# Frequency-domain block mixing with soft shrinkage on 64 x 64 token images

A Trainium2 kernel in raw Bass, and a series of changes to it. Each change is traced through the code, then its result is given.

The kernel transforms each of two images along width and height with matmuls, mixes channels in eight blocks per frequency with a two-layer network and soft shrinkage, and transforms back. A middle phase works on sums and differences of the two images over ten items, two for each of five mode groups, and a last phase mixes the modes twice more. `order()` lists every unit of tensor-engine work, and `Plan` gives each one a place in a ring of four two-bank PSUM slots and its counts for the vector and scalar engines, which evacuate the slots. The tensor, scalar and vector engines walk this one list. The semaphores `filled`, `vec_emptied` and `act_emptied` order the slots, while counters such as `y_joined`, `s_joined` and `updated` order the SBUF buffers that the engines and DMAs share.

## The inputs

The reference program's inputs, by name, type and shape:

~~~text
x: float32 [2, 64, 64, 384]
L0_conv_w1: float32 [2, 8, 48, 48]
L0_conv_b1: float32 [2, 8, 48]
L0_conv_w2: float32 [2, 8, 48, 48]
L0_conv_b2: float32 [2, 8, 48]
L1_conv_w1: float32 [2, 8, 48, 48]
L1_conv_b1: float32 [2, 8, 48]
L1_conv_w2: float32 [2, 8, 48, 48]
L1_conv_b2: float32 [2, 8, 48]
L2_conv_w1: float32 [8, 48, 48, 2]
L2_conv_b1: float32 [8, 48, 2]
L2_conv_w2: float32 [8, 48, 48, 2]
L2_conv_b2: float32 [8, 48, 2]
L3_conv_w1: float32 [2, 8, 48, 48]
L3_conv_b1: float32 [2, 8, 48]
L3_conv_w2: float32 [2, 8, 48, 48]
L3_conv_b2: float32 [2, 8, 48]
~~~

## The kernel

This version passes the check below. Parts that the changes do not touch are left out, as marked.

~~~python
import numpy as np
B, H, W, C = 2, 64, 64, 384
NB = 8
BS = C // NB
P = 128
NT = C // P
HP = H // 2
KW = W // 2 + 1
Q = 64
TOK = H * W
MODES = KW * H
BANK = 512
UNIT = 2 * BANK
UNITS = 4
HALF = 64
ROWS = HALF + BS
PAIRS = NB // 2
LAMBDA = 0.01
S1_BANK = 3
S1_UNITS = -(-HP // (2 * S1_BANK))
T1_UNITS = -(-KW // 2)
GROUPS = [7, 7, 7, 6, 6]
STEPS = PAIRS * len(GROUPS)
STEP_COLS = 2 * H * max(GROUPS)
INV_UNITS = 4
HP_UNIT = HP // INV_UNITS
ITEMS = 2 * len(GROUPS)
A_SLOTS = 7
C_SLOTS, R_SLOTS = 9, 4
L3_LAG = 2
G_SLOTS, SPLIT_SLOTS, OUT_SLOTS = 6, 3, 4
PREP_OPERANDS, PREP_STEPS = 6, 18
def step_of(n):
    q = n // PAIRS
    return q, n % PAIRS, sum(GROUPS[:q]), GROUPS[q]
def inverse_banks(u):
    return 2 * u + 1, (2 * u + 2) % (2 * INV_UNITS)
def bank_modes(m):
    return [0, KW - 1, 1, 2, 3] if m == 0 else list(range(4 * m, 4 * m + 4))
def ahead(o, key, of):
    o.remove(key)
    o.insert(o.index(of), key)
def order():
    o = []
    for i in range(B):
        o += [("S1", i, u, t) for u in range(S1_UNITS) for t in range(NT)]
        if i == 0:
            o += [("PR",)]
        o += [("T1", i, v) for v in range(T1_UNITS)]
        for n in range(STEPS + 4):
            if n < STEPS:
                o += [("S2", i, n)]
            if n >= 4:
                o += [("TA", i, n - 4)]
            if 0 <= n - 1 < STEPS:
                o += [("S3", i, n - 1)]
            if 0 <= n - 2 < STEPS:
                o += [("S4", i, n - 2)]
        o += inverse_order(i)
        ahead(o, ("5A", i, 0, 0), ("TA", i, STEPS - 2))
        ahead(o, ("5A", i, 0, 1), ("TA", i, STEPS - 1))
    o += [("CF", 0, h) for h in range(2)]
    for z in range(ITEMS + 2):
        if z < ITEMS:
            o += [("H1", z, 0), ("H1", z, 1)]
        if z < ITEMS:
            if z + 1 < ITEMS:
                o += [("CF", z + 1, 0)]
            o += [("H2", z, 0)]
        if z >= 2:
            o += [("CI", z - 2, 0)]
        if z < ITEMS:
            o += [("H1", z, 2), ("H1", z, 3)]
            if z + 1 < ITEMS:
                o += [("CF", z + 1, 1)]
        if z >= 2:
            o += [("CI", z - 2, 1)]
        if z < ITEMS:
            o += [("H2", z, 1)]
    for i in range(B):
        for n in range(STEPS + L3_LAG + 1):
            if n < STEPS:
                o += [("3L2", i, n)]
            if 0 <= n - L3_LAG < STEPS:
                o += [("3L3", i, n - L3_LAG)]
            if n < STEPS:
                o += [("4L2", i, n)]
            if 0 <= n - L3_LAG < STEPS:
                o += [("4L3", i, n - L3_LAG)]
            if 0 <= n - L3_LAG - 1 < STEPS:
                o += [("TC", i, n - L3_LAG - 1)]
        o += last_inverse_order(i)
        ahead(o, ("5C", i, 0, 0), ("TC", i, STEPS - 2))
        ahead(o, ("5C", i, 0, 1), ("TC", i, STEPS - 1))
    return o
def inverse_order(i):
    def s(stage, t):
        return [(stage, i, t, u) for u in range(INV_UNITS)]
    def interleaved(t):
        return [key for pair in zip(s("6A", t), s("2A", t + 1)) for key in pair]
    return s("5A", 0) + s("5A", 1) + s("2A", 0) + s("5A", 2) + interleaved(0) + interleaved(1) + s("6A", 2)
def last_inverse_order(i):
    o = [("5C", i, t, u) for t in range(2) for u in range(INV_UNITS)]
    for n in range(NT * INV_UNITS + 2):
        if n < NT * INV_UNITS:
            o += [("2C", i, n // INV_UNITS, n % INV_UNITS)]
        if n >= 2:
            o += [("6C", i, (n - 2) // INV_UNITS, (n - 2) % INV_UNITS)]
        if n == INV_UNITS - 1:
            o += [("5C", i, 2, u) for u in range(INV_UNITS)]
    return o
class Plan:
    VECTOR = {"PR", "TA", "2C"}
    SCALAR = {"S2", "S3", "H1", "3L2", "3L3", "TC"}
    def __init__(self):
        self.order = order()
        self.unit = {key: n for n, key in enumerate(self.order)}
        self.vec, self.act, v, a = {}, {}, 0, 0
        for key in self.order:
            lone = key[0] == "T1" and key[2] == T1_UNITS - 1 or key[0] == "CI" and key[2] == 1
            if key[0] not in self.SCALAR and not (key[0] == "S1" and key[2] == S1_UNITS - 1):
                v += 1
                self.vec[key] = v
            if key[0] not in self.VECTOR and not lone:
                a += 1
                self.act[key] = a
def constants():
    def cos(a, n):
        return np.cos(2 * np.pi * (a % n) / n).round(17) + 0.0
    def sin(a, n):
        a = a % n
        s = np.sin(2 * np.pi * a / n)
        return np.where((2 * a) % n == 0, 0.0, s)
# ... lines 134 to 165 left out
    for b in range(NB):
        lo = HALF * (b % 2)
        fwd_c[:, :, b // 2, lo:lo + BS] = 64 * cas[:, b * BS:(b + 1) * BS].reshape(NT, P, BS)
        inv_c[b // 2, lo:lo + BS] = cas[b * BS:(b + 1) * BS] / (B * H * W * C / 32)
    parts = {"identity": np.eye(P), "dft_w": dft_w, "dft_h": dft_h, "inv_h": inv_h, "inv_h_flip": inv_h_flip,
             "inv_w": inv_w, "inv_w_flip": inv_w_flip}
    parts = {n: a.reshape(P, -1).astype(np.float32) for n, a in parts.items()}
    return (parts, fwd_c.transpose(1, 0, 2, 3).reshape(P, -1).astype(np.float32),
            inv_c.transpose(1, 0, 2).reshape(ROWS, -1).astype(np.float32))
W3, W4 = 2 * PAIRS * ROWS, NB * 2 * HALF
FWD, INV, V3, V4 = NT * PAIRS * ROWS, PAIRS * C, 2 * PAIRS * ROWS, NB * HALF
def build(nc, x, consts, fwd_c_dram, inv_c_dram, conv_w3, conv_w4, conv_bias, l1_w3, l1_bias, l1_q, l1_e, l1_t,
# ... lines 178 to 183 left out
    ALU = mybir.AluOpType
    ACT = mybir.ActivationFunctionType
    plan = Plan()
    ctx = ExitStack()
    with ctx:
        def sb(name, n):
            return ctx.enter_context(nc.sbuf_tensor(name, [P, n], F32))
        def sem(name):
            return ctx.enter_context(nc.semaphore(name))
        def dram(name, shape):
            return nc.dram_tensor(name, shape, F32, kind="Internal").ap()
# ... lines 195 to 201 left out
        RX = sb("RX", NT * HP * P)
        ra_at = nc.sbuf_base
        RA = sb("RA", (A_SLOTS + 4) * STEP_COLS)
        rb_at = nc.sbuf_base
        RB = sb("RB", KW * PAIRS * ROWS)
        RD = sb("RD", KW * C)
        RW = sb("RW", W3 + W4 + NB)
        const = sb("const", consts.shape[1])
        inv_w_parts = ctx.enter_context(nc.sbuf_tensor("inv_w_parts", [P, 2, P], F32R))
        folds = sb("folds", 2 * H)
        small = sb("small", 2 + NB)
        def cst(name):
            at, n = const_at[name]
            return const[:, at:at + n]
# ... lines 216 to 218 left out
        X = RX[:, :].rearrange("p (h c) -> p h c", c=C)
        def A(t):
            n = P * KW
            return RD[:, t * n:(t + 1) * n].rearrange("p (r k) -> p r k", k=KW)
        def padded(k):
            a = RB[:, k * PAIRS * ROWS:(k + 1) * PAIRS * ROWS]
            return bass.AP(a.tensor, a.offset, [list(a.ap[0]), [ROWS, PAIRS], [HALF, 2], [1, BS]])
        Bpair = RB[:, :].rearrange("p (k g r) -> p k g r", g=PAIRS, r=ROWS)
        D = RD[:, :].rearrange("p (k c) -> p k c", c=C)
        def E(t):
            n = P * HP
            return RB[:, t % 2 * n:(t % 2 + 1) * n].rearrange("p (r h) -> p r h", h=HP)
        def G(t, v):
            at = 2 * P * HP + (INV_UNITS * t + v) % G_SLOTS * UNIT
            return RB[:, at:at + UNIT]
        assert 2 * P * HP + G_SLOTS * UNIT <= KW * PAIRS * ROWS
        def ra(slot, cols):
            return RA[:, slot * STEP_COLS:slot * STEP_COLS + cols]
        def modes_a(i, n):
            return ra((i * STEPS + n) % A_SLOTS, 2 * H * step_of(n)[3])
        def shrunk(slot, nk):
            return ra(A_SLOTS + slot, 2 * H * nk)
        def hidden(slot):
            return ra(A_SLOTS + 2 + slot, STEP_COLS)
        def modes_c(i, n):
            at = (i * STEPS + n + 6) % C_SLOTS * STEP_COLS
            return RX[:, at:at + 2 * H * step_of(n)[3]]
        def update_c(i, n):
            at = (C_SLOTS + (i * STEPS + n) % R_SLOTS) * STEP_COLS
            return RX[:, at:at + 2 * H * step_of(n)[3]]
        assert (C_SLOTS + R_SLOTS) * STEP_COLS <= NT * HP * P
        AN = [RA[:, t * MODES:(t + 1) * MODES] for t in range(NT)]
# ... lines 251 to 255 left out
        def split(t, v):
            return split_g[(INV_UNITS * t + v) % SPLIT_SLOTS]
        def out_slot(i, t, v):
            at = 2 * P * HP + ((i * NT + t) * INV_UNITS + v) % OUT_SLOTS * UNIT
            return RB[:, at:at + UNIT]
# ... lines 261 to 266 left out
        N = STEP_COLS // 2
        def y(q, s):
            at = (q % 2 * 4 + s) * NT * N
            return RX[:, at:at + NT * N].rearrange("p (t n) -> p t n", t=NT)[:, :, 0:H * GROUPS[q]]
        def in_region(region, at, sizes):
            views = []
            for n in sizes:
                views.append(region[:, at:at + n])
                at += n
            return views
# ... lines 277 to 283 left out
        def by_pair(a):
            return a.rearrange("p (g n) -> p g n", n=N)
# ... lines 286 to 299 left out
        psum = ctx.enter_context(nc.psum_tensor("psum", [P, UNITS * UNIT], F32))
        def unit(key):
            at = plan.unit[key] % UNITS * UNIT
            return psum[:, at:at + UNIT]
        def banks(key):
            return unit(key).rearrange("p (a n) -> p a n", a=2)
# ... lines 306 to 335 left out
        def wait_filled(eng, key):
            eng.wait_ge(filled, plan.unit[key] + 1)
        def wait_emptied(eng, key):
            if key in plan.vec:
                eng.wait_ge(vec_emptied, plan.vec[key])
            if key in plan.act:
                eng.wait_ge(act_emptied, plan.act[key])
        def a_stores(i, n):
            s = i * STEPS + n
            return sum(32 + 16 * (m % STEPS % PAIRS == 0) for m in range(s % A_SLOTS, s + 1, A_SLOTS))
        def wait_modes_stored(eng, i, n):
            eng.wait_ge(modes_stored[(i * STEPS + n) % A_SLOTS], a_stores(i, n))
        def wait_all_modes_stored(eng, i):
            for n in range(STEPS - A_SLOTS, STEPS):
                wait_modes_stored(eng, i, n)
        def updates_a(i, n):
            return i * STEPS + n + 1
# ... lines 353 to 371 left out
        def wait_updated_c(eng, *key):
            eng.wait_ge(updated, c_count[key])
        def edge_of(n):
            q, _, k0, nk = step_of(n)
            return 0 if q == 0 else nk - 1 if q == len(GROUPS) - 1 else None
        block = ctx.enter_context(nc.Block())
        @block.sync
        def _(sp):
            sp.dma_start(const[:, :], consts).then_inc(consts_loaded, 16)
            def load_x(i, u):
                h = slice(2 * S1_BANK * u, min(HP, 2 * S1_BANK * (u + 1)))
                sp.dma_start(X[:, h], x[i].rearrange("(h p) c -> p h c", p=P)[:, h]).then_inc(x_loaded[u], 16)
# ... lines 384 to 388 left out
            def mirror(i, q):
                nk, k0 = GROUPS[q], sum(GROUPS[:q])
                for g in range(PAIRS):
                    wait_modes_stored(sp, i, q * PAIRS + g)
                dst = mirrored[i, :, k0 * H:(k0 + nk) * H].rearrange("c (k h) -> k c h", h=H)
                sp.dma_start(dst, spectrum[i, C:0:-1, k0:k0 + nk, 1].rearrange("c k h -> k c h")
                             ).then_inc(mirrored_stored[q], 16)
            def load_y(q):
                nk, k0 = GROUPS[q], sum(GROUPS[:q])
                sp.wait_ge(mirrored_stored[q], 16 * B)
                for i in range(B):
                    for t in range(NT):
                        sp.dma_start(y(q, 2 * i)[:, t].rearrange("p (k h) -> p k h", h=H),
                                     spectrum[i, t * P:(t + 1) * P, k0:k0 + nk, 0]).then_inc(y_loaded[q % 2], 16)
                    sp.dma_start(y(q, 2 * i + 1), mirrored[i, :, k0 * H:(k0 + nk) * H].rearrange("(t p) n -> p t n", p=P)
                                 ).then_inc(y_loaded[q % 2], 16)
            def load_an(z):
                q, b = z // 2, z % 2
                n0, n = sum(GROUPS[:q]) * H, GROUPS[q] * H
                src = flipped[b].rearrange("(g s c) n -> s c g n", s=2, c=BS)
                for s in range(2):
                    sp.dma_start(an[b][s * HALF:s * HALF + BS, :, 0:n], src[s, :, :, n0:n0 + n]
                                 ).then_inc(an_loaded[b], 16)
            def load_conv(n):
                a = conv_at[n]
                sp.dma_start(a[:, 0:W3], conv_w3[n]).then_inc(conv_loaded[n], 16)
                sp.dma_start(a[0:ROWS, W3:W3 + W4], conv_w4[n]).then_inc(conv_loaded[n], 16)
                sp.dma_start(a[0:ROWS, W3 + W4:], conv_bias[n]).then_inc(conv_loaded[n], 16)
# ... lines 417 to 435 left out
            for z in range(ITEMS - 2):
                wait_filled(sp, ("H1", z, PAIRS - 1))
                load_an(z + 2)
                if z % 2 == 1 and z // 2 + 2 < len(GROUPS):
                    load_y(z // 2 + 2)
            def load_step(i, n):
                q, g, k0, nk = step_of(n)
                s = i * STEPS + n
                if s == 3:
                    wait_filled(sp, ("CF", ITEMS - 1, 1))
                if s >= C_SLOTS:
                    wait_filled(sp, ("TC", (s - C_SLOTS) // STEPS, (s - C_SLOTS) % STEPS))
                dst = modes_c(i, n).rearrange("p (k a h) -> p k a h", a=2, h=H)
                for b in range(2):
# ... lines 450 to 469 left out
        def _(pool):
# ... lines 471 to 490 left out
            for z in range(ITEMS):
                q, b = z // 2, z % 2
                n0, n = sum(GROUPS[:q]) * H, GROUPS[q] * H
                wait_emptied(pool, ("CI", z, 0))
                wait_emptied(pool, ("CI", z, 1))
                dst = update[b, 0:C, n0:n0 + n].rearrange("(t p) n -> p t n", p=P)
                pool.dma_start(dst, result[b][:, :, 0:n]).then_inc(result_stored[b], 16)
# ... lines 498 to 515 left out
        def _(pe):
            def take(key):
                at = plan.unit[key]
                if at >= UNITS:
                    wait_emptied(pe, plan.order[at - UNITS])
                return unit(key)
            def s1(i, u, t):
                key = ("S1", i, u, t)
                if t == 0:
                    pe.wait_ge(x_loaded[u], 16 * (i + 1))
                bank = take(key)
                n = 4 * KW
# ... lines 528 to 532 left out
            def prep_product():
                bank = take(("PR",))
                pe.wait_ge(prep_step, PREP_OPERANDS)
                for b in range(NB):
                    mm = nc.tensor.matmul(bank[0:ROWS, b * BS:(b + 1) * BS], prep["q"][0:BS, b * ROWS:(b + 1) * ROWS],
                                          prep["e"][0:BS, b * BS:(b + 1) * BS], start=True, stop=True)
                mm.then_inc(filled, 1)
            def t1(i, v):
                key = ("T1", i, v)
                if v == 0:
                    for t in range(NT):
                        for u in (S1_UNITS - 2, S1_UNITS - 1):
                            wait_emptied(pe, ("S1", i, u, t))
                bank = take(key)
                for k in range(2 * v, min(2 * v + 2, KW)):
# ... lines 548 to 551 left out
            def s2(i, n):
# ... lines 553 to 555 left out
                if g == 0:
                    last = (k0 + nk - 1) // 2
                    for v in (last - 1, last):
                        wait_emptied(pe, ("T1", i, v))
                for k in range(nk):
                    mm = nc.tensor.matmul(bank[0:ROWS, k * P:(k + 1) * P], Bpair[:, k0 + k, g], dft_h,
                                          start=True, stop=True)
                mm.then_inc(filled, 1)
            def mix_first(key, layer, n, src):
# ... lines 565 to 567 left out
                for a in range(2):
                    for b in range(2):
                        rows = slice(b * HALF, b * HALF + BS)
                        dst = bank[0:ROWS, b * BANK:b * BANK + nk * H].rearrange("p (k h) -> p k h", h=H)
                        mm = nc.tensor.matmul(dst, w3[layer][rows, a, g], src[rows, :, a], start=a == 0, stop=a == 1)
                mm.then_inc(filled, 1)
            def mix_second(key, layer, n, slot, first):
                _, g, _, nk = step_of(n)
                bank = take(key)
                wait_emptied(pe, first)
                for a in range(2):
                    for b in range(2):
# ... lines 580 to 584 left out
            def turn(key, n, src):
                nk = step_of(n)[3]
                bank = take(key)
                for k in range(nk):
                    mm = nc.tensor.transpose(bank[:, k * P:k * P + ROWS], src[0:ROWS, k * P:(k + 1) * P],
                                             identity[0:ROWS, 0:ROWS])
                mm.then_inc(filled, 1)
            def s5(key, matrix, turned):
                _, i, t, u = key
                if t == 0:
                    modes = [k for m in inverse_banks(u) for k in bank_modes(m)]
                    n = max(n for n in range(STEPS) if step_of(n)[1] == PAIRS - 1 and step_of(n)[2] <= max(modes))
                    wait_emptied(pe, (turned, i, n))
                bank = take(key)
                for half, m in enumerate(inverse_banks(u)):
                    at = half * BANK
                    for k in bank_modes(m):
# ... lines 602 to 606 left out
            def t2(key, s5_stage):
                _, i, t, v = key
                if v == 0:
                    for u in range(INV_UNITS):
                        wait_emptied(pe, (s5_stage, i, t, u))
                bank = take(key)
                for k in range(HP_UNIT):
                    mm = nc.tensor.transpose(bank[:, k * P:(k + 1) * P], E(t)[:, :, v * HP_UNIT + k], identity)
                mm.then_inc(filled, 1)
            def s6a(key):
                _, i, t, v = key
                bank = take(key)
                wait_emptied(pe, ("2A", i, t, v))
                n = 2 * KW
                for k in range(HP_UNIT):
# ... lines 622 to 625 left out
            def s6c(key):
                _, i, t, v = key
                bank = take(key)
                wait_emptied(pe, ("2C", i, t, v))
                for half in range(2):
                    cols = slice(half * BANK, (half + 1) * BANK)
                    for n, (matrix, g) in enumerate(((0, 0), (1, 0), (0, 1))):
                        mm = nc.tensor.matmul(bank[:, cols], inv_w_parts[:, matrix], split(t, v)[g][:, cols],
                                              start=n == 0, stop=n == 2)
                mm.then_inc(filled, 1)
            def cf(z, h):
                key, q, b = ("CF", z, h), z // 2, z % 2
                n = GROUPS[q] * H
                bank = take(key)
                pe.wait_ge(y_joined, 2 * q + b + 1)
                for half in range(2):
                    for t in range(NT):
# ... lines 643 to 645 left out
            def h1(z, g):
                key, q, b = ("H1", z, g), z // 2, z % 2
                n = GROUPS[q] * H
                if g == 0:
                    pe.wait_ge(an_loaded[b], 32 * (q + 1))
                wait_emptied(pe, ("CF", z, g // 2))
                bank = take(key)
                for s, src in enumerate((kf[b], an[b])):
                    for r in range(2):
                        rows = slice(r * HALF, r * HALF + BS)
                        mm = nc.tensor.matmul(bank[0:ROWS, r * BANK:r * BANK + n], v3_view[rows, s, g],
                                              src[rows, g, 0:n], start=s == 0, stop=s == 1)
                mm.then_inc(filled, 1)
            def h2(z, h):
                key, q = ("H2", z, h), z // 2
                n = GROUPS[q] * H
                wait_emptied(pe, ("H1", z, 2 * h + 1))
                bank = take(key)
                for half in range(2):
                    for r in range(2):
                        mm = nc.tensor.matmul(bank[r * HALF:(r + 1) * HALF, half * BANK:half * BANK + n],
                                              v4_view[0:ROWS, 2 * (2 * h + half) + r],
                                              hidden(half)[0:ROWS, r * N:r * N + n], start=True, stop=True)
                mm.then_inc(filled, 1)
            def ci(z, h):
                key, q, b = ("CI", z, h), z // 2, z % 2
                n = GROUPS[q] * H
                bank = take(key)
                pe.wait_ge(s_joined, 3 * q + b + 2)
                for half, t in enumerate(((0, 1), (2,))[h]):
                    for g in range(PAIRS):
                        mm = nc.tensor.matmul(bank[:, half * BANK:half * BANK + n],
                                              inv_c_view[0:ROWS, g, t * P:(t + 1) * P], s_sum[b][0:ROWS, g, 0:n],
                                              start=g == 0, stop=g == PAIRS - 1)
                mm.then_inc(filled, 1)
            pe.wait_ge(consts_loaded, 16)
            pe.wait_ge(pads_zeroed, PAIRS)
            for key in plan.order:
                stage = key[0]
                if stage == "S1":
                    s1(*key[1:])
                elif stage == "PR":
                    prep_product()
                elif stage == "T1":
                    t1(*key[1:])
                elif stage == "S2":
                    s2(*key[1:])
                elif stage == "S3":
                    _, i, n = key
                    wait_emptied(pe, ("S2", i, n))
                    if i == 0 and n == 0:
                        pe.wait_ge(conv_signed, 3)
                    mix_first(key, 0, n, modes_a(i, n))
                elif stage == "S4":
                    _, i, n = key
                    mix_second(key, 0, n, n % 2, ("S3", i, n))
                elif stage == "TA":
                    _, i, n = key
                    pe.wait_ge(updated, updates_a(i, n))
                    turn(key, n, modes_a(i, n))
                elif stage == "5A":
                    s5(key, cst("inv_h_flip"), "TA")
                elif stage == "2A":
                    t2(key, "5A")
                elif stage == "6A":
                    s6a(key)
                elif stage == "CF":
                    if key == ("CF", 0, 0):
                        pe.wait_ge(mix_loaded, 64)
                    cf(*key[1:])
                elif stage == "H1":
                    h1(*key[1:])
                elif stage == "H2":
                    h2(*key[1:])
                elif stage == "CI":
                    ci(*key[1:])
                elif stage == "3L2":
                    _, i, n = key
                    if i == 0 and n == 0:
                        pe.wait_ge(conv_signed, 7)
                    wait_updated_c(pe, "J", i, n)
                    mix_first(key, 1, n, modes_c(i, n))
                elif stage == "4L2":
                    _, i, n = key
                    mix_second(key, 1, n, 0, ("3L2", i, n))
                elif stage == "3L3":
                    _, i, n = key
                    wait_updated_c(pe, "L2", i, n)
                    mix_first(key, 2, n, modes_c(i, n))
                elif stage == "4L3":
                    _, i, n = key
                    mix_second(key, 2, n, 1, ("3L3", i, n))
                elif stage == "TC":
                    _, i, n = key
                    wait_updated_c(pe, "L3", i, n)
                    turn(key, n, modes_c(i, n))
                elif stage == "5C":
                    s5(key, cst("inv_h"), "TC")
                elif stage == "2C":
                    t2(key, "5C")
                elif stage == "6C":
                    if key == ("6C", 0, 0, 0):
                        pe.wait_ge(consts_split, 2)
                    s6c(key)
        def s1_views(key, half):
            _, i, u, t = key
            h0 = 2 * S1_BANK * u + half * S1_BANK
            nh = min(S1_BANK, HP - h0)
            dst = A(t).rearrange("p (a h) k -> p h a k", h=HP)[:, h0:h0 + nh]
            src = banks(key)[:, half, 0:nh * 4 * KW].rearrange("p (h a k) -> p h a k", a=4, k=KW)
            return dst, src
        def t1_views(key, half):
            k = 2 * key[2] + half
            return padded(k), banks(key)[:, half, 0:C].rearrange("p (g b c) -> p g b c", b=2, c=BS)
        def turn_views(key):
            _, i, n = key
            _, g, k0, nk = step_of(n)
            src = unit(key)[:, 0:nk * P].rearrange("p (k b c) -> p k b c", b=2, c=HALF)[:, :, :, 0:BS]
            dst = D[:, k0:k0 + nk, 2 * g * BS:2 * (g + 1) * BS].rearrange("p k (b c) -> p k b c", b=2)
            return dst, src
        def s5_views(key, half):
            _, i, t, u = key
            m = inverse_banks(u)[half]
            dst = E(t).rearrange("p (j q) h -> p q j h", j=2)[:, 8 * m:8 * m + 8]
            return dst, banks(key)[:, half].rearrange("p (q j h) -> p q j h", j=2, h=HP)
        def s6a_views(key, half):
            _, i, t, v = key
            n = HP_UNIT
            h0 = 2 * HP_UNIT * v + half * n
            dst = AN[t].rearrange("p (w h) -> p w h", h=H)[:, :, h0:h0 + n]
            return dst, banks(key)[:, half, 0:n * KW].rearrange("p (h w) -> p w h", w=KW)
        def o_views(key, n, slot):
            nk = step_of(n)[3]
            dst = shrunk(slot, nk)[0:ROWS].rearrange("p (a n) -> p a n", a=2)
            return dst, banks(key)[0:ROWS, :, 0:nk * H]
        @block.scalar
        def _(act):
            def copy(dst, src):
                return nc.scalar.activation(dst, src, ACT.Copy)
            def load(name, n, src):
                parts, n_rows, cols = src.shape
                at = {"v0": 0, "q0": 4 * PAIRS * BS + V3, "e0": 4 * PAIRS * BS + V3 + 3 * NB * ROWS,
                      "t0": 4 * PAIRS * BS + V3 + 3 * NB * ROWS + 4 * NB * BS}[name]
                dst = RA[0:n_rows, at:at + parts * cols]
                act.dma_start(dst.rearrange("p (a c) -> p a c", c=cols), src.rearrange("a p c -> p a c")
                              ).then_inc(prep_loaded, 16)
# ... lines 792 to 800 left out
            def above(key, n, slot):
                dst, src = o_views(key, n, slot)
                wait_filled(act, key)
                nc.scalar.activation(dst, src, ACT.Relu, bias=minus_lambda_l0 if key[0] == "S4" else minus_lambda
                                     ).then_inc(act_emptied, 1)
# ... lines 806 to 814 left out
            for key in plan.order:
# ... lines 816 to 875 left out
                elif stage == "H2":
# ... lines 877 to 879 left out
                    if z > 0:
                        act.wait_ge(vec_emptied, plan.vec["H2", z - 1, h])
                    elif h == 0:
                        act.wait_ge(flipped_stored[NT - 1], 16 * B)
# ... lines 884 to 926 left out
        def _(vec):
            def copy(dst, src):
                return nc.vector.tensor_copy(dst, src)
            folds_done = fold_added = updates = 0
            steps = 0
            def fold(re, im):
# ... lines 933 to 935 left out
                zr, zi = folds[0:ROWS, 0:H], folds[0:ROWS, H:2 * H]
                nc.vector.tensor_tensor(zr[:, 1:H], re[:, 1:H], re[:, H - 1:0:-1], ALU.add)
                nc.vector.tensor_tensor(zi[:, 1:H], im[:, 1:H], im[:, H - 1:0:-1], ALU.subtract)
                nc.vector.tensor_scalar(zr[:, 0:1], re[:, 0:1], 2.0, None, ALU.mult)
                nc.vector.memset(zi[:, 0:1], 0.0).then_inc(folded, 1)
                folds_done += 1
            def add_to(modes, n, src, edge, edge_scale):
# ... lines 943 to 945 left out
                src = src[0:ROWS].rearrange("p (a k h) -> p a k h", a=2, h=H)
                k = slice(1, nk) if edge == 0 else slice(0, nk - 1) if edge is not None else slice(0, nk)
                if edge is not None:
                    fold(src[:, 0, edge], src[:, 1, edge])
                last = nc.vector.tensor_tensor(m[:, :, k], m[:, :, k], src[:, :, k], ALU.add)
                if edge is not None:
                    vec.wait_ge(folded, folds_done)
                    last = nc.vector.scalar_tensor_tensor(
                        out=m[:, :, edge], in0=folds[0:ROWS].rearrange("p (a h) -> p a h", a=2), scalar=edge_scale,
                        in1=m[:, :, edge], op0=ALU.mult, op1=ALU.add)
                updates += 1
                if edge is not None:
                    fold_added = updates
                last.then_inc(updated, 1)
            def shrink(key, n, slot):
                dst, src = o_views(key, n, slot)
                vec.wait_ge(act_emptied, plan.act[key])
                nc.vector.scalar_tensor_tensor(out=dst, in0=src, scalar=LAMBDA / 64 if key[0] == "S4" else LAMBDA, in1=dst, op0=ALU.add, op1=ALU.min
                                               ).then_inc(vec_emptied, 1)
            def join(i, n):
                s = i * STEPS + n
                vec.wait_ge(modes_loaded[s % C_SLOTS], 32 * (s // C_SLOTS + 1))
                vec.wait_ge(update_loaded[s % R_SLOTS], 64 * (s // R_SLOTS + 1))
                add_to(modes_c(i, n), n, update_c(i, n), edge_of(n), 1.0)
            def step(ins):
                nonlocal steps
                steps += 1
                ins.then_inc(prep_step, 1)
            def after_steps():
                vec.wait_ge(prep_step, steps)
            def blocks(name, r, n=P):
                return prep[name][0:n].rearrange("p (b r) -> p b r", r=r)
            def prepare_operands():
                vec.wait_ge(prep_loaded, 64)
                q0, q1, q = (blocks(n, ROWS, BS) for n in ("q0", "q1", "q"))
                step(nc.vector.tensor_tensor(q[:, :, 0:HALF], q0[:, :, 0:HALF], q1[:, :, 0:HALF], ALU.add))
                step(nc.vector.tensor_tensor(q[:, :, HALF:], q0[:, :, HALF:], q1[:, :, HALF:], ALU.subtract))
                step(nc.vector.tensor_tensor(prep["e"][0:BS], prep["e0"][0:BS], prep["e1"][0:BS], ALU.subtract))
                after_steps()
                step(nc.vector.tensor_scalar(q[:, :, 0:BS], q[:, :, 0:BS], 0.5, None, ALU.mult))
                step(nc.vector.tensor_scalar(q[:, :, HALF:], q[:, :, HALF:], 0.5, None, ALU.mult))
                step(nc.vector.scalar_tensor_tensor(out=prep["e"][0:BS], in0=prep["e"][0:BS], scalar=0.5,
                                                    in1=prep["d"][0:BS], op0=ALU.mult, op1=ALU.add))
                assert steps == PREP_OPERANDS
                step(nc.vector.memset(prep["w4"][0:ROWS], 0.0))
                step(nc.vector.memset(prep["v"], 0.0))
                step(nc.vector.tensor_tensor(prep["vs"], prep["v0"], prep["v1"], ALU.add))
                step(nc.vector.tensor_tensor(prep["vd"], prep["v0"], prep["v1"], ALU.subtract))
                step(nc.vector.tensor_tensor(prep["t0"][0:ROWS], prep["t0"][0:ROWS], prep["t1"][0:ROWS], ALU.add))
                after_steps()
                v = prep["v"].rearrange("p (s g r) -> p s g r", s=2, r=ROWS)
                vs, vd = (blocks(n, BS) for n in ("vs", "vd"))
                for s, lo, part in ((0, 0, vs), (0, HALF, vd), (1, 0, vd), (1, HALF, vs)):
                    step(nc.vector.tensor_scalar(v[:, s, :, lo:lo + BS], part, 0.5, None, ALU.mult))
                step(nc.vector.tensor_scalar(prep["t0"][HALF:ROWS], prep["t0"][HALF:ROWS], 0.5, None, ALU.mult))
            def finish_prep(key):
                wait_filled(vec, key)
                after_steps()
                w4_new = blocks("w4", HALF, ROWS)[:, :, 0:BS]
                nc.vector.tensor_copy(w4_new, unit(key)[0:ROWS, 0:NB * BS].rearrange("p (b c) -> p b c", c=BS)
                                      ).then_inc(vec_emptied, 1)
                vec.wait_ge(vec_emptied, plan.vec[key])
                step(nc.vector.tensor_tensor(w4_new, w4_new, blocks("t0", BS, ROWS), ALU.add))
                step(nc.vector.memset(folds[:, :], 0.0))
                assert steps == PREP_STEPS
            def sign(layer):
                vec.wait_ge(conv_loaded[layer], 64 if layer == 0 else 48)
                part = w3[layer][:, 1, :, 0:BS]
                nc.vector.tensor_scalar(part, part, -1.0, None, ALU.mult).then_inc(conv_signed, 1)
                if layer == 0:
                    whole = conv_at[0][0:ROWS, W3:W3 + W4]
                    nc.vector.tensor_scalar(whole, whole, 1 / 64, None, ALU.mult).then_inc(conv_signed, 1)
                    vec.wait_ge(conv_signed, 2)
                part = w4[layer][HALF:ROWS, :, :, 0]
                nc.vector.tensor_scalar(part, part, -1.0, None, ALU.mult).then_inc(conv_signed, 1)
            def sum_plane(q, i):
                vec.wait_ge(y_loaded[q % 2], 16 * 2 * (NT + 1) * (q // 2 + 1))
                nc.vector.tensor_tensor(y(q, 2 * i), y(q, 2 * i), y(q, 2 * i + 1), ALU.add).then_inc(y_summed, 1)
            def join_planes(q, d):
                vec.wait_ge(y_summed, B * (q + 1))
                nc.vector.tensor_tensor(y(q, 1 + 2 * d), y(q, 0), y(q, 2), (ALU.add, ALU.subtract)[d]
                                        ).then_inc(y_joined, 1)
            def sum_planes(q):
                for i in range(B):
                    sum_plane(q, i)
                for d in range(B):
                    join_planes(q, d)
            nc.vector.memset(small[:, 0:1], -LAMBDA).then_inc(lambda_set, 1)
            nc.vector.memset(small[:, 1:2], -LAMBDA / 64).then_inc(lambda_set, 1)
            vec.wait_ge(consts_loaded, 16)
            copy(inv_w_parts[:, 0], cst("inv_w")).then_inc(consts_split, 1)
            vec.wait_ge(consts_split, 1)
            nc.vector.tensor_tensor(inv_w_parts[:, 1], cst("inv_w"), inv_w_parts[:, 0], ALU.subtract
                                    ).then_inc(consts_split, 1)
            for key in plan.order:
                stage = key[0]
                if key not in plan.vec:
                    continue
                if stage == "S1":
                    wait_filled(vec, key)
                    copy(*s1_views(key, 1)).then_inc(vec_emptied, 1)
                    if key == ("S1", 0, 1, NT - 1):
                        prepare_operands()
                        sign(0)
                elif stage == "PR":
                    finish_prep(key)
                elif stage == "T1":
                    wait_filled(vec, key)
                    half = 0 if key[2] == T1_UNITS - 1 else 1
                    copy(*t1_views(key, half)).then_inc(vec_emptied, 1)
                elif stage == "S4":
                    _, i, n = key
                    shrink(key, n, n % 2)
                    vec.wait_ge(vec_emptied, plan.vec[key])
                    add_to(modes_a(i, n), n, shrunk(n % 2, step_of(n)[3]), edge_of(n), 0.5)
                elif stage == "TA":
                    wait_filled(vec, key)
                    copy(*turn_views(key)).then_inc(vec_emptied, 1)
                elif stage in ("5A", "5C"):
                    wait_filled(vec, key)
                    copy(*s5_views(key, 1)).then_inc(vec_emptied, 1)
                elif stage == "2A":
                    _, i, t, v = key
                    wait_filled(vec, key)
                    copy(G(t, v)[:, BANK:], unit(key)[:, BANK:]).then_inc(vec_emptied, 1)
                elif stage == "6A":
                    if key[2:] == (0, 0):
                        wait_all_modes_stored(vec, key[1])
                    wait_filled(vec, key)
                    copy(*s6a_views(key, 1)).then_inc(vec_emptied, 1)
                    if key == ("6A", 1, 1, 0):
                        sum_plane(0, 0)
                    elif key == ("6A", 1, 1, 2):
                        sum_plane(0, 1)
                    elif key == ("6A", 1, 1, 3):
                        join_planes(0, 0)
                    elif key == ("6A", 1, 2, 0):
                        join_planes(0, 1)
                elif stage == "CF":
                    _, z, h = key
                    n = GROUPS[z // 2] * H
                    wait_filled(vec, key)
                    copy(kf[z % 2][0:ROWS, 2 * h + 1, 0:n], banks(key)[0:ROWS, 1, 0:n]).then_inc(vec_emptied, 1)
                elif stage == "H2":
                    _, z, h = key
                    q, b = z // 2, z % 2
                    n = GROUPS[q] * H
                    src = banks(key)[0:ROWS, :, 0:n]
                    r = shrunk(h, GROUPS[q])[0:ROWS].rearrange("p (a n) -> p a n", a=2)
                    if b == 0 and h == 0 and q > 0:
                        vec.wait_ge(s_joined, 3 * q)
                    vec.wait_ge(act_emptied, plan.act[key])
                    nc.vector.scalar_tensor_tensor(out=s_of[b][0:ROWS, 2 * h:2 * h + 2, 0:n], in0=src, scalar=LAMBDA,
                                                   in1=r, op0=ALU.add, op1=ALU.min).then_inc(vec_emptied, 1)
                    if b == 1:
                        vec.wait_ge(vec_emptied, plan.vec[key])
                        part = slice(2 * h, 2 * h + 2)
                        nc.vector.tensor_tensor(s_sum[0][0:ROWS, part, 0:n], s_of[0][0:ROWS, part, 0:n],
                                                s_of[1][0:ROWS, part, 0:n], ALU.add).then_inc(s_joined, 1)
                    if b == 1 and h == 1:
                        nc.vector.tensor_tensor(s_sum[1][0:ROWS, :, 0:n], s_of[0][0:ROWS, :, 0:n],
                                                s_of[1][0:ROWS, :, 0:n], ALU.subtract).then_inc(s_joined, 1)
                        if q == 0:
                            sign(1)
                            sign(2)
                    if b == 0 and h == 0 and q + 1 < len(GROUPS):
                        sum_planes(q + 1)
                elif stage == "CI":
                    _, z, h = key
                    q, b = z // 2, z % 2
                    n = GROUPS[q] * H
                    if q > 0:
                        vec.wait_ge(result_stored[b], 32 * q)
                    wait_filled(vec, key)
                    src = banks(key)[:, 1, 0:n] if h == 0 else unit(key)[:, 0:n]
                    copy(result[b][:, 1 + h, 0:n], src).then_inc(vec_emptied, 1)
                elif stage == "4L2":
                    _, i, n = key
                    if n == 0:
                        join(i, 0)
                        join(i, 1)
                    shrink(key, n, 0)
                    if n + 2 < STEPS:
                        join(i, n + 2)
                    vec.wait_ge(vec_emptied, plan.vec[key])
                    add_to(modes_c(i, n), n, shrunk(0, step_of(n)[3]), edge_of(n), 0.5)
                elif stage == "4L3":
# ... lines 1133 to 1136 left out
                elif stage == "2C":
                    _, i, t, v = key
                    vec.wait_ge(high_written, (i * NT + t) * INV_UNITS + v + 1)
                    high, low = split(t, v)
                    nc.vector.tensor_tensor(low[:, :], unit(key), high[:, :], ALU.subtract).then_inc(vec_emptied, 1)
                elif stage == "6C":
                    _, i, t, v = key
# ... lines 1144 to 1182 left out
def kernel(x, **weights):
# ... lines 1184 to 1191 left out
    first, first_bias, q, e, t = lay_out_hartley(*layers[1])
    parts, fwd_c, inv_c = constants()
    const_at, at = {}, 0
    for name, a in parts.items():
        const_at[name] = (at, a.shape[1])
        at += a.shape[1]
    arrays = {
        "x": np.asarray(x).reshape(B, TOK, C),
        "consts": np.concatenate(list(parts.values()), 1),
        "fwd_c": fwd_c,
        "inv_c": inv_c,
# ... lines 1203 to 1213 left out
    ins = [nc.dram_tensor(n, a.shape, mybir.dt.float32, kind="ExternalInput").ap() for n, a in arrays.items()]
    out = nc.dram_tensor("out", (B, TOK, C), mybir.dt.float32, kind="ExternalOutput").ap()
# ... lines 1216 to 1219 left out
~~~

## The check

Each version is built for the chip and then run in the instruction-level simulator with its race detector on. The run must end, and the outputs must be finite and agree with the reference within bounds. A version can fail by a data race (a PSUM bank conflict among them), a semaphore race, a deadlock, NaN or inf, wrong values, a read of memory that it has not written, or a refusal by the build. The simulator fills memory that was never written with NaN and refuses most reads of bytes that still belong to an earlier tile.

## Change 1, to the kernel above

~~~diff
--- before.py
+++ after.py
@@ -37,9 +37,6 @@
     return 2 * u + 1, (2 * u + 2) % (2 * INV_UNITS)
 def bank_modes(m):
     return [0, KW - 1, 1, 2, 3] if m == 0 else list(range(4 * m, 4 * m + 4))
-def ahead(o, key, of):
-    o.remove(key)
-    o.insert(o.index(of), key)
 def order():
     o = []
     for i in range(B):
@@ -57,20 +54,16 @@
             if 0 <= n - 2 < STEPS:
                 o += [("S4", i, n - 2)]
         o += inverse_order(i)
-        ahead(o, ("5A", i, 0, 0), ("TA", i, STEPS - 2))
-        ahead(o, ("5A", i, 0, 1), ("TA", i, STEPS - 1))
     o += [("CF", 0, h) for h in range(2)]
     for z in range(ITEMS + 2):
         if z < ITEMS:
             o += [("H1", z, 0), ("H1", z, 1)]
+        if z >= 2:
+            o += [("CI", z - 2, 0)]
         if z < ITEMS:
             if z + 1 < ITEMS:
                 o += [("CF", z + 1, 0)]
-            o += [("H2", z, 0)]
-        if z >= 2:
-            o += [("CI", z - 2, 0)]
-        if z < ITEMS:
-            o += [("H1", z, 2), ("H1", z, 3)]
+            o += [("H2", z, 0), ("H1", z, 2), ("H1", z, 3)]
             if z + 1 < ITEMS:
                 o += [("CF", z + 1, 1)]
         if z >= 2:
@@ -90,8 +83,6 @@
             if 0 <= n - L3_LAG - 1 < STEPS:
                 o += [("TC", i, n - L3_LAG - 1)]
         o += last_inverse_order(i)
-        ahead(o, ("5C", i, 0, 0), ("TC", i, STEPS - 2))
-        ahead(o, ("5C", i, 0, 1), ("TC", i, STEPS - 1))
     return o
 def inverse_order(i):
     def s(stage, t):
@@ -671,7 +662,7 @@
                 key, q, b = ("CI", z, h), z // 2, z % 2
                 n = GROUPS[q] * H
                 bank = take(key)
-                pe.wait_ge(s_joined, 3 * q + b + 2)
+                pe.wait_ge(s_joined, 2 * q + b + 1)
                 for half, t in enumerate(((0, 1), (2,))[h]):
                     for g in range(PAIRS):
                         mm = nc.tensor.matmul(bank[:, half * BANK:half * BANK + n],
@@ -1073,17 +1064,11 @@
                         wait_all_modes_stored(vec, key[1])
                     wait_filled(vec, key)
                     copy(*s6a_views(key, 1)).then_inc(vec_emptied, 1)
-                    if key == ("6A", 1, 1, 0):
-                        sum_plane(0, 0)
-                    elif key == ("6A", 1, 1, 2):
-                        sum_plane(0, 1)
-                    elif key == ("6A", 1, 1, 3):
-                        join_planes(0, 0)
-                    elif key == ("6A", 1, 2, 0):
-                        join_planes(0, 1)
                 elif stage == "CF":
                     _, z, h = key
                     n = GROUPS[z // 2] * H
+                    if z == 0 and h == 0:
+                        sum_planes(0)
                     wait_filled(vec, key)
                     copy(kf[z % 2][0:ROWS, 2 * h + 1, 0:n], banks(key)[0:ROWS, 1, 0:n]).then_inc(vec_emptied, 1)
                 elif stage == "H2":
@@ -1093,18 +1078,16 @@
                     src = banks(key)[0:ROWS, :, 0:n]
                     r = shrunk(h, GROUPS[q])[0:ROWS].rearrange("p (a n) -> p a n", a=2)
                     if b == 0 and h == 0 and q > 0:
-                        vec.wait_ge(s_joined, 3 * q)
+                        vec.wait_ge(s_joined, 2 * q)
                     vec.wait_ge(act_emptied, plan.act[key])
                     nc.vector.scalar_tensor_tensor(out=s_of[b][0:ROWS, 2 * h:2 * h + 2, 0:n], in0=src, scalar=LAMBDA,
                                                    in1=r, op0=ALU.add, op1=ALU.min).then_inc(vec_emptied, 1)
-                    if b == 1:
+                    if b == 1 and h == 1:
                         vec.wait_ge(vec_emptied, plan.vec[key])
-                        part = slice(2 * h, 2 * h + 2)
-                        nc.vector.tensor_tensor(s_sum[0][0:ROWS, part, 0:n], s_of[0][0:ROWS, part, 0:n],
-                                                s_of[1][0:ROWS, part, 0:n], ALU.add).then_inc(s_joined, 1)
-                    if b == 1 and h == 1:
-                        nc.vector.tensor_tensor(s_sum[1][0:ROWS, :, 0:n], s_of[0][0:ROWS, :, 0:n],
-                                                s_of[1][0:ROWS, :, 0:n], ALU.subtract).then_inc(s_joined, 1)
+                        parts = [s[0:ROWS, :, 0:n] for s in s_of]
+                        for d, op in enumerate((ALU.add, ALU.subtract)):
+                            nc.vector.tensor_tensor(s_sum[d][0:ROWS, :, 0:n], parts[0], parts[1], op
+                                                    ).then_inc(s_joined, 1)
                         if q == 0:
                             sign(1)
                             sign(2)
~~~

The change drops the `ahead` reordering, issues `("CI", z - 2, 0)` before `("H2", z, 0)`, moves the sums and joins of group 0 from the 6A units into a `sum_planes(0)` call at `("CF", 0, 0)`, and fills both `s_sum` buffers after the second H2 half. Two things are to be checked: whether `s_joined` reaches `2 * q + b + 1` exactly when `s_sum[b]` is complete, and whether `y_joined` rises without the vector engine waiting on the CF matmuls it releases.

The vector engine adds to `s_joined` only under `if b == 1 and h == 1:`, at unit `("H2", 2q + 1, 1)`. After `vec.wait_ge(vec_emptied, plan.vec[key])` has shown the last write of `s_of`, the loop fills all of `s_sum[0]`, then all of `s_sum[1]`, with one increment each. Group q moves the count from 2q to 2q + 2, so `2 * q + b + 1` is met by the operation that completes `s_sum[b]`. The next refill belongs to `("H2", 2q + 3, 1)`, listed after `("CI", 2q + 1, 1)`. The Trainium skill (TensorE: Matmul & The Clock Gate) states that matmuls complete in program order, so the old sums have been read by then.

`sum_planes(0)` stands above `wait_filled(vec, key)` for `("CF", 0, 0)`. It waits only on `y_loaded` and `y_summed`, and it raises `y_joined` to 2, which covers the values 1 and 2 that `cf` awaits for group 0. Group q + 1 is joined at `("H2", 2q, 0)`, while its first CF unit, `("CF", 2q + 2, 0)`, is listed in iteration 2q + 1. No wait leads back to the matmuls it releases. Every slot and count is computed from the edited list, and the dropped `ahead` calls leave the 5A and 5C units after all the TA and TC units they wait for.

Verdict: it passes the check.

Result: the version passed the check.

## Change 2, to the kernel above

~~~diff
--- before.py
+++ after.py
@@ -671,7 +671,7 @@
                 key, q, b = ("CI", z, h), z // 2, z % 2
                 n = GROUPS[q] * H
                 bank = take(key)
-                pe.wait_ge(s_joined, 3 * q + b + 2)
+                pe.wait_ge(s_joined, 4 * q + b + 3)
                 for half, t in enumerate(((0, 1), (2,))[h]):
                     for g in range(PAIRS):
                         mm = nc.tensor.matmul(bank[:, half * BANK:half * BANK + n],
~~~

The change raises the `s_joined` value that the tensor engine awaits before each CI unit from `3 * q + b + 2` to `4 * q + b + 3`. Two things are to be checked: whether `s_sum[b]` still holds the sums of group `q` when the CI matmuls read it, and whether H2 units issued before each CI unit raise `s_joined` to the awaited value.

`s_sum[0]` is rewritten in halves at `("H2", 2q + 1, 0)` and `("H2", 2q + 1, 1)`, and `s_sum[1]` at the latter only. In the order, `("CI", 0, 1)` precedes `("H2", 3, 0)`, and `("CI", 1, 1)` precedes `("H2", 3, 1)`. The Trainium skill (TensorE: Matmul & The Clock Gate) states that matmuls complete in program order, and each rewrite follows the evacuation of its H2 unit, so the sums of a group survive until its CI matmuls have read them.

Each group adds 3 to `s_joined`: one at half 0, two at half 1. Units `("CI", 0, h)` await 3, which group 0 supplies. Units `("CI", 1, h)` await 4, and `("H2", 3, 0)`, listed just before them, supplies it. `("CI", 2, 0)` has q = 1 and b = 0 and awaits 7, but groups 0 and 1 supply only 6.

The seventh increment belongs to `("H2", 5, 0)`, in iteration z = 5. The tensor engine stands at `("CI", 2, 0)` in z = 4. The vector engine passes `("H2", 4, 0)`, which adds nothing, and then waits for `("CI", 2, 0)` to be filled. Both must pass that unit to reach the increment, so the circle closes.

Verdict: it deadlocks.

Result: the version deadlocked.

~~~text
DeadlockException: Deadlock detected!
simulate(): machine quiescent with 45 timeline(s) still parked — deadlock:
  core 0 I-200: parked on SemWait { wait: SyncWait { sync_type: semaphore, id: 100, ant_name: Some("filled"), wait_mode: sem_ge_imm, wait_value: Some(348), wait_reg: None }, receive_overhead_ns: 0 }
  core 0 I-3807: parked on DeviceAcquire { device: Engine { engine: PE, component: WAIT_STAGE }, role: OTHER, parts: DeviceParts { mask: 65535, mode: 0 } }
  core 0 I-3807: parked on SemWait { wait: SyncWait { sync_type: semaphore, id: 139, ant_name: Some("s_joined"), wait_mode: sem_ge_imm, wait_value: Some(7), wait_reg: None }, receive_overhead_ns: 29 }
  core 0 I-3808: parked on DeviceAcquire { device: Engine { engine: PE, component: WAIT_STAGE }, role: OTHER, parts: DeviceParts { mask: 65535, mode: 0 } }
[cut]
~~~

## Change 3, to the kernel above

~~~diff
--- before.py
+++ after.py
@@ -57,8 +57,6 @@
             if 0 <= n - 2 < STEPS:
                 o += [("S4", i, n - 2)]
         o += inverse_order(i)
-        ahead(o, ("5A", i, 0, 0), ("TA", i, STEPS - 2))
-        ahead(o, ("5A", i, 0, 1), ("TA", i, STEPS - 1))
     o += [("CF", 0, h) for h in range(2)]
     for z in range(ITEMS + 2):
         if z < ITEMS:
~~~

The change removes the two `ahead` calls for stage 5A, so all 5A units follow the last TA unit, while the 5C calls stay. Two things are to be checked: whether `take` in the new order waits for the evacuation of the unit that last held each `psum` slot, and whether each 5A unit's `wait_emptied` covers every mode of `D` it reads.

`unit` places a key at `plan.unit[key] % UNITS`, and `take` waits for `plan.order[at - UNITS]`; both are computed from the edited list. Its tail now reads `("TA", i, 17)`, `("S4", i, 19)`, `("TA", i, 18)`, `("TA", i, 19)`, then the four units `("5A", i, 0, u)`. They take the slots of those four units in turn. `wait_emptied` awaits `vec_emptied` for a TA unit, which only the vector engine evacuates, and both counts for S4. Every slot is therefore empty before it is refilled.

`("5A", i, 0, 0)` reads banks 1 and 2, modes 4 to 11. The groups start at modes 0, 7, 14, 21 and 27, so its wait names step 7, the last pair of group 1. Unit 1 reads modes 12 to 19 and names step 11. Units 2 and 3 reach modes 27 and 32 and name step 19. `vec_emptied` rises in list order, so each count includes all earlier TA copies into `D`. Tiles t = 1 and t = 2 follow unit 3 on the tensor queue and inherit its wait.

The TA units themselves wait on `updated`, raised by S4 work that stands earlier in the list, so no wait turns back on itself.

Verdict: it passes the check.

Result: the version passed the check.

## Change 4, to the kernel above

~~~diff
--- before.py
+++ after.py
@@ -1093,7 +1093,7 @@
                     src = banks(key)[0:ROWS, :, 0:n]
                     r = shrunk(h, GROUPS[q])[0:ROWS].rearrange("p (a n) -> p a n", a=2)
                     if b == 0 and h == 0 and q > 0:
-                        vec.wait_ge(s_joined, 3 * q)
+                        vec.wait_ge(s_joined, 4 * q)
                     vec.wait_ge(act_emptied, plan.act[key])
                     nc.vector.scalar_tensor_tensor(out=s_of[b][0:ROWS, 2 * h:2 * h + 2, 0:n], in0=src, scalar=LAMBDA,
                                                    in1=r, op0=ALU.add, op1=ALU.min).then_inc(vec_emptied, 1)
~~~

The change raises the `s_joined` value that the vector engine awaits before the first H2 write of each later group from `3 * q` to `4 * q`. Two things are to be checked: whether the additions and subtractions of earlier groups have finished reading `s_of` before it is overwritten, and whether `s_joined` can reach `4 * q` from increments issued ahead of that wait.

The reads of `s_of` for a group are three vector operations, each with one increment of `s_joined`: the half-0 addition at `("H2", 2q + 1, 0)`, then the half-1 addition and the full subtraction at `("H2", 2q + 1, 1)`. A count of 3q therefore already means that all reads of groups 0 to q - 1 are done. A wait for `4 * q` is stricter, so it cannot let an overwrite through early.

The first such wait is at `("H2", 2, 0)`, where q = 1 and the awaited value is 4. Group 0 has supplied 3. The fourth increment is the half-0 addition at `("H2", 3, 0)`, which the vector engine itself issues later, behind this same wait. It stands there with `s_joined` at 3, waiting for an instruction of its own queue.

The other engines then run dry. The tensor engine goes on through `("CI", 0, 0)`, `("H1", 2, 2)` and `("H1", 2, 3)`. At `("CF", 3, 1)` its `take` needs the slot used four units earlier, that of `("H2", 2, 0)`, which the vector engine has not emptied. The scalar engine waits for `("CF", 3, 1)` to be filled, and nothing can move.

Verdict: it deadlocks.

Result: the version deadlocked.

~~~text
DeadlockException: Deadlock detected!
simulate(): machine quiescent with 6 timeline(s) still parked — deadlock:
  Core 0: DVE waits for an instruction of its own.
  Core 0: DVE is stuck at I-8730 (EventSemaphore, just before kernel.py:1098): s_joined (Sem139) is 3 and must be >= 4. DVE I-8753 (TensorTensor, kernel.py:1103) would add 1, but comes 12 instructions after this wait, on the same engine; 11 more instructions would add to it.
  Core 0: PE is stuck at I-3676 (EventSemaphore, just before kernel.py:643): vec_emptied (Sem101) is 228 and must be >= 229. DVE I-8731 (TensorScalarPtr, kernel.py:1098) would add 1, but comes 1 instruction after I-8730, where DVE is stuck; 200 more instructions would add to it.
[cut]
~~~

## Change 5, on top of change 1

~~~diff
--- before.py
+++ after.py
@@ -37,6 +37,9 @@
     return 2 * u + 1, (2 * u + 2) % (2 * INV_UNITS)
 def bank_modes(m):
     return [0, KW - 1, 1, 2, 3] if m == 0 else list(range(4 * m, 4 * m + 4))
+def ahead(o, key, of):
+    o.remove(key)
+    o.insert(o.index(of), key)
 def order():
     o = []
     for i in range(B):
@@ -54,16 +57,20 @@
             if 0 <= n - 2 < STEPS:
                 o += [("S4", i, n - 2)]
         o += inverse_order(i)
+        ahead(o, ("5A", i, 0, 0), ("TA", i, STEPS - 2))
+        ahead(o, ("5A", i, 0, 1), ("TA", i, STEPS - 1))
     o += [("CF", 0, h) for h in range(2)]
     for z in range(ITEMS + 2):
         if z < ITEMS:
             o += [("H1", z, 0), ("H1", z, 1)]
+        if z < ITEMS:
+            if z + 1 < ITEMS:
+                o += [("CF", z + 1, 0)]
+            o += [("H2", z, 0)]
         if z >= 2:
             o += [("CI", z - 2, 0)]
         if z < ITEMS:
-            if z + 1 < ITEMS:
-                o += [("CF", z + 1, 0)]
-            o += [("H2", z, 0), ("H1", z, 2), ("H1", z, 3)]
+            o += [("H1", z, 2), ("H1", z, 3)]
             if z + 1 < ITEMS:
                 o += [("CF", z + 1, 1)]
         if z >= 2:
@@ -1067,8 +1074,6 @@
                 elif stage == "CF":
                     _, z, h = key
                     n = GROUPS[z // 2] * H
-                    if z == 0 and h == 0:
-                        sum_planes(0)
                     wait_filled(vec, key)
                     copy(kf[z % 2][0:ROWS, 2 * h + 1, 0:n], banks(key)[0:ROWS, 1, 0:n]).then_inc(vec_emptied, 1)
                 elif stage == "H2":
@@ -1078,17 +1083,17 @@
                     src = banks(key)[0:ROWS, :, 0:n]
                     r = shrunk(h, GROUPS[q])[0:ROWS].rearrange("p (a n) -> p a n", a=2)
                     if b == 0 and h == 0 and q > 0:
-                        vec.wait_ge(s_joined, 2 * q)
+                        vec.wait_ge(s_joined, 4 * q)
                     vec.wait_ge(act_emptied, plan.act[key])
                     nc.vector.scalar_tensor_tensor(out=s_of[b][0:ROWS, 2 * h:2 * h + 2, 0:n], in0=src, scalar=LAMBDA,
                                                    in1=r, op0=ALU.add, op1=ALU.min).then_inc(vec_emptied, 1)
-                    if b == 1 and h == 1:
+                    if b == 1:
                         vec.wait_ge(vec_emptied, plan.vec[key])
-                        parts = [s[0:ROWS, :, 0:n] for s in s_of]
+                        parts = [s[0:ROWS, 2 * h:2 * h + 2, 0:n] for s in s_of]
                         for d, op in enumerate((ALU.add, ALU.subtract)):
-                            nc.vector.tensor_tensor(s_sum[d][0:ROWS, :, 0:n], parts[0], parts[1], op
+                            nc.vector.tensor_tensor(s_sum[d][0:ROWS, 2 * h:2 * h + 2, 0:n], parts[0], parts[1], op
                                                     ).then_inc(s_joined, 1)
-                        if q == 0:
+                        if q == 0 and h == 1:
                             sign(1)
                             sign(2)
                     if b == 0 and h == 0 and q + 1 < len(GROUPS):
~~~

The change restores `ahead` and the H2-before-CI order, writes both `s_sum` buffers per H2 half with the vector wait at `4 * q`, and removes `sum_planes(0)` from CF. Two things are to be checked: whether CI reads each `s_sum[b]` after both halves are written and before the next group overwrites them, and whether `y_joined` is still raised for group 0 before `cf` awaits it.

Each group now adds 4 to `s_joined`: both buffers at half 0, both again at half 1. The CI wait is still `2 * q + b + 1`, so `("CI", 0, 0)` asks for 1, met when only half 0 of `s_sum[0]` is written. Further, `("H2", 3, 0)` now rewrites half of `s_sum[1]` and is listed before `("CI", 1, 0)`, which still needs group 0 there. Both are faults, but they lie in iterations z = 2 and z = 3, and the tensor engine must pass `("CF", 0, 0)` first.

`cf` at `("CF", 0, 0)` waits for `y_joined` to reach `2 * q + b + 1` = 1. The version it starts from joined group 0 by `sum_planes(0)` at this unit, and the diff deletes that call. What is left is `sum_planes(q + 1)` at H2 units with b = 0 and h = 0, whose first call is group 1 at `("H2", 0, 0)`.

The tensor engine stands before the matmuls of `("CF", 0, 0)` with `y_joined` at 0. The vector engine reaches `wait_filled(vec, key)` for that same unit and waits for those matmuls. `("H2", 0, 0)` lies behind both engines' waits, so no increment ever comes.

Verdict: it deadlocks.

Result: the version deadlocked.

~~~text
DeadlockException: Deadlock detected!
simulate(): machine quiescent with 48 timeline(s) still parked — deadlock:
  core 0 I-170: parked on SemWait { wait: SyncWait { sync_type: semaphore, id: 100, ant_name: Some("filled"), wait_mode: sem_ge_imm, wait_value: Some(311), wait_reg: None }, receive_overhead_ns: 0 }
  core 0 I-3479: parked on DeviceAcquire { device: Engine { engine: PE, component: WAIT_STAGE }, role: OTHER, parts: DeviceParts { mask: 65535, mode: 0 } }
  core 0 I-3479: parked on SemWait { wait: SyncWait { sync_type: semaphore, id: 136, ant_name: Some("y_joined"), wait_mode: sem_ge_imm, wait_value: Some(1), wait_reg: None }, receive_overhead_ns: 29 }
  core 0 I-3480: parked on DeviceAcquire { device: Engine { engine: PE, component: WAIT_STAGE }, role: OTHER, parts: DeviceParts { mask: 65535, mode: 0 } }
[cut]
~~~
